# A change to a kernel

A Trainium2 kernel in raw Bass. Each change is traced through the code before it is run; then its result is given, and at the end why.

## The inputs

From the reference program:

~~~python
kernel_name = 'mk_early_fusion_embed_d1_tok_img1024_r4_8ea54d'
~~~

The reference program's inputs, by name, type and shape:

~~~text
x: float32 [8, 3, 224, 224]
x_txt: int32 [8, 512]
L0_tok_W1: float32 [768, 256]
L0_tok_b1: float32 [256]
L0_tok_W2: float32 [256, 256]
L0_tok_b2: float32 [256]
L0_txt_emb_table: float32 [64, 179]
L0_txt_proj_w: float32 [77, 2112]
L0_txt_proj_b: float32 [77]
L0_txt_window: float32 [64]
L0_attn_W_in: float32 [256, 768]
L0_attn_b_in: float32 [768]
L0_attn_short_w: float32 [768, 3]
L0_attn_short_b: float32 [768]
L0_attn_W1: float32 [3, 64]
L0_attn_b1: float32 [64]
L0_attn_f1: float32 [64]
L0_attn_W2: float32 [64, 64]
L0_attn_b2: float32 [64]
L0_attn_f2: float32 [64]
L0_attn_W3: float32 [64, 256]
L0_attn_b3: float32 [256]
L0_attn_filter_bias: float32 [256]
L0_attn_W_out: float32 [256, 256]
L0_attn_b_out: float32 [256]
L0_ffn_ln_gamma: float32 [256]
L0_ffn_ln_beta: float32 [256]
L0_ffn_fc1_q: int32 [256, 1024]
L0_ffn_fc1_scales: float32 [2, 1024]
L0_ffn_fc1_bias: float32 [1024]
L0_ffn_fc2_q: int32 [1024, 256]
L0_ffn_fc2_scales: float32 [8, 256]
L0_ffn_fc2_bias: float32 [256]
~~~

## The kernel

This version passes the check below. Parts that the changes do not touch are left out, as marked.

~~~python
from contextlib import ExitStack
import numpy as np
import concourse.bass as bass
from concourse import mybir
F32 = mybir.dt.float32
F32R = mybir.dt.float32r
I32 = mybir.dt.int32
ALU = mybir.AluOpType
ACT = mybir.ActivationFunctionType
B = 8
NPATCH = 196
NTXT = 512
L = NPATCH + NTXT
D = 256
KP = 768
WID = 3 * D
HID = 64
FF = 1024
V = 64
DEMB = 179
DST = D - DEMB
NF = 64
FR = 1 + NTXT // NF
KF = NF // 2 + 1
T = 118
NT = L // T
NQ = 3
BL = L // NQ
ND = 2 * BL
CH = L // 2
RB = V + FR + 2
EPS = 1e-5
SMALL = dict(ident=128, b1=2, fbias=2, gamma=2, beta=2, fb1=8, gate=30, signs=2, iota_col=1)
MAGIC = 1.5 * 2.0 ** 23
SIN_C = (6.28125, 0.0019350051879882812, 3.019916e-07)
PARTS = ((0, 0), (0, 1), (1, 0))
def bc(ap, axis, n):
    ap = ap.unsqueeze(axis)
    shape = list(ap.shape)
    shape[axis] = n
    return ap.broadcast_to(shape)
class Semaphores:
    def __init__(self, sem):
# ... lines 44 to 71 left out
        self.kt_ready = sem("kt_ready")
        self.kt_done = sem("kt_done")
        self.kraw_ready = sem("kraw_ready")
        self.kraw_done = sem("kraw_done")
        self.kf_steps = sem("kf_steps")
        self.dft_split = sem("dft_split")
        self.rows_split = sem("rows_split")
        self.win_split = sem("win_split")
        self.fc1_split = sem("fc1_split")
        self.fc1_raw = sem("fc1_raw")
        self.fc1_bias = sem("fc1_bias")
        self.fc1_fold = sem("fc1_fold")
        self.fc2_raw = sem("fc2_raw")
        self.fc2_split = sem("fc2_split")
        self.gbias_done = sem("gbias_done")
        self.pwr_const = sem("pwr_const")
        self.h1_ready = sem("h1_ready")
        self.h1_done = sem("h1_done")
        self.onehot_done = sem("onehot_done")
        self.h_ready = sem("h_ready")
        self.h_done = sem("h_done")
        self.hb_done = sem("hb_done")
        self.st1_done = sem("st1_done")
        self.mv1_done = sem("mv1_done")
        self.va1_done = sem("va1_done")
        self.rs1_done = sem("rs1_done")
        self.ln1_done = sem("ln1_done")
        self.xt_ready = sem("xt_ready")
        self.xt_hi = sem("xt_hi")
        self.xt_done = sem("xt_done")
        self.u_ready = sem("u_ready")
        self.u_first = sem("u_first")
        self.u_tap1 = sem("u_tap1")
        self.u_done = sem("u_done")
        self.u_edge = sem("u_edge")
        self.v_done = sem("v_done")
        self.vt_ready = sem("vt_ready")
        self.vt_hi = sem("vt_hi")
        self.vt_done = sem("vt_done")
        self.vf_ready = sem("vf_ready")
        self.vf_done = sem("vf_done")
        self.far_done = sem("far_done")
        self.pw_done = sem("pw_done")
        self.y_ready = sem("y_ready")
        self.y_done = sem("y_done")
        self.o_ready = sem("o_ready")
        self.h2_done = sem("h2_done")
        self.st2_done = sem("st2_done")
        self.mv2_done = sem("mv2_done")
        self.va2_done = sem("va2_done")
        self.rs2_done = sem("rs2_done")
        self.ln2_done = sem("ln2_done")
        self.coef_done = sem("coef_done")
        self.r_done = sem("r_done")
        self.res_done = sem("res_done")
        self.zt_ready = sem("zt_ready")
        self.zt_hi = sem("zt_hi")
        self.zt_done = sem("zt_done")
        self.f1_ready = sem("f1_ready")
        self.f1_done = sem("f1_done")
        self.at_lo_first = sem("at_lo_first")
        self.at_lo = sem("at_lo")
        self.f2_ready = sem("f2_ready")
        self.ob_done = sem("ob_done")
def program(nc, a, out):
    with ExitStack() as ctx:
        def sb(name, shape, dt=F32):
            return ctx.enter_context(nc.sbuf_tensor(name, shape, dt))
        def sem(name):
            return ctx.enter_context(nc.semaphore(name))
        bk = ctx.enter_context(nc.psum_tensor("banks", [128, 8, 512], F32))
        up_bank = lambda u: (7, 4, 5, 6)[u % 4] if u < 8 else (5, 6, 7)[(u - 8) % 3]
        down_bank = lambda t: (7, 4, 5)[t // 2]
        small = sb("small", [128, sum(SMALL.values())])
        w1 = sb("w1", [128, KP // 128, D])
        w2 = sb("w2", [128, 2, D])
        win = sb("win", [128, 2, 2, WID], F32R)
        gbias = sb("gbias", [128, 6, 3])
        wout = sb("wout", [128, 2, D])
        biases = sb("biases", [T, 2, D])
        fc1 = sb("fc1", [128, 2, 2, FF], F32R)
        fc2 = sb("fc2", [128, 2, 8, D], F32R)
        dft = sb("dft", [T, 2, 2, 4, T], F32R)
        idft = sb("idft", [T, 4, BL])
        kf = sb("kf", [T, 2, NQ, 2, D])
        rowb = sb("rowb", [RB, 2, D], F32R)
        mhalf = sb("mhalf", [T, 2 * NT])
# ... lines 159 to 163 left out
        xt = sb("xt", [128, 2, 2, L + 2], F32R)
        uc_all = sb("uc", [128, 6 * L])
        with nc.sbuf_tensor("vt", [T, 2, 2, NQ, D], F32R) as vt:
            pass
        xf1 = sb("xf1", [T, 2, NQ, D])
        xp = sb("xp", [128, KP // 128, NPATCH])
        frame_consts = sb("frame_consts", [128, (4 - 2) * NQ * D - KP // 128 * NPATCH])
        xf0 = sb("xf0", [T, 2, NQ, D])
        vf_all = sb("vf", [128, 4 * NQ * D])
        h2 = sb("h2", [T, NT, D])
        res = sb("res", [T, NT, D])
        with nc.sbuf_tensor("proj", [128, KF, DST], F32) as proj:
            pass
        zt = sb("zt", [128, 2, 2, L], F32R)
        with nc.sbuf_tensor("setup", [128, 2 * 8 * CH], F32) as setup_all:
            pass
        at = sb("at", [128, 2, 8, CH], F32R)
        full = sb("full", [128, 2, CH])
        st = sb("st", [T, NT, 6])
        dif = sb("dif", [T, NT, 2])
        mv1 = sb("mv1", [T, NT, 2])
        va1 = sb("va1", [T, NT])
        rs1 = sb("rs1", [T, NT])
        mv2 = sb("mv2", [T, NT, 2])
        va2 = sb("va2", [T, 2, NT])
        rs2 = sb("rs2", [T, 2, NT])
        coef = sb("coef", [T, 2, NT])
        at_column, view = 0, {}
        for name, width in SMALL.items():
            view[name] = small[:, at_column:at_column + width]
            at_column += width
        ident, b1, fbias, gamma, beta, fb1 = (view[n] for n in ("ident", "b1", "fbias", "gamma", "beta", "fb1"))
        gate = view["gate"].rearrange("p (m n) -> p m n", m=6)
        sgn = view["signs"][0:T, :]
        iotap = view["iota_col"][0:V, :]
        bout, fb2 = biases[:, 0, :], biases[:, 1, :]
        ids = ids_all[0:V, 0:NTXT].bitcast(I32)
        rowe = ids_all[V:V + FR, :].rearrange("p (b c) -> p b c", b=B)
        h = h_all[0:T, :].rearrange("p (t c) -> p t c", t=NT)
        vf = vf_all[0:T, :].rearrange("p (j r q c) -> p j r q c", j=2, r=2, q=NQ)
        yt = vf_all[:, NT * D:NT * D + 2 * L].rearrange("p (h t) -> p h t", h=2)
        ta = h2[:, :, :].rearrange("p (r q) c -> p r q c", r=2)
        tb = ln[:, :, :].rearrange("p (r q) c -> p r q c", r=2)
        uc = uc_all[:, :].rearrange("p (m t) -> p m t", m=6)
        xf = (xf0, xf1)
        far = uc_all[0:T, 2 * L:2 * L + 8 * D].rearrange("p (j a b q c) -> p j a b q c", j=2, a=2, b=2, q=1)
        frames_in = frame_consts[0:NF, 0:V + 2 * KF + 1]
        iotar, dftw, wnd = frames_in[:, 0:V], frames_in[:, V:V + 2 * KF], frames_in[:, V + 2 * KF:V + 2 * KF + 1]
        ln_all = ln[:, :, :].rearrange("p t c -> p (t c)")
        enc = ln_all[0:36, 0:2 * DST].rearrange("p (g o) -> p g o", g=2)
        hidden = ln_all[0:HID + 1, 2 * DST:2 * DST + HID + D + 2]
        fw2, fw3, ffreq = hidden[:, 0:HID], hidden[:, HID:HID + D], hidden[0:HID, HID + D:HID + D + 2]
        first = h2[0:4, :, :].rearrange("p t c -> p (t c)")[:, 0:L + HID]
        pet, fw1 = first[:, 0:L], first[:, L:L + HID]
        ohf = setup_all[0:NF, 0:FR * B * V].rearrange("p (f v) -> p f v", v=V)
        quant = setup_all[:, 0:2 * FF].bitcast(I32)
        scale = setup_all[:, 2 * FF:4 * FF]
        idf = ids[:, 0:FR * B]
        sqv = uc_all[:, 0:36 * 2 * KF].rearrange("p (g k) -> p g k", g=36)
        mag = h_all[:, 0:36 * KF].rearrange("p (g k) -> p g k", g=36)
        root, inv = sqv[:, :, 0:KF], sqv[:, :, KF:2 * KF]
        fh1 = uc_all[0:HID + 1, 36 * 2 * KF:36 * 2 * KF + L]
        fh2 = uc_all[0:HID + 1, 36 * 2 * KF + L:36 * 2 * KF + 2 * L]
        ang = vf_all[0:HID, 0:L].rearrange("p (c t) -> p c t", c=2)
        turns = vf_all[0:HID, L:2 * L].rearrange("p (c t) -> p c t", c=2)
        win_raw = vf_all[:, 2 * WID:4 * WID].rearrange("p (k n) -> p k n", k=2)
        dft_raw = ln_all[:, 2 * D:2 * D + 8 * T]
        row_raw = setup_all[0:RB, FR * B * V:FR * B * V + D]
        oht_raw = setup_all[V:RB, FR * B * V + D:FR * B * V + D + L]
        fc1_raw = scale.rearrange("p (k n) -> p k n", k=2)
        decay = res[:, :, :]
        krt = h2[:, :, :].rearrange("p (r q) c -> p r q c", r=2)
        text_loads = [(idf, a["ids_frames"]), (frames_in, a["frame_consts"])]
        filter_loads = [(first, a["filter_first"]), (hidden, a["filter_hidden"])]
        spectrum_loads = [(dft_raw, a["dft"]), (decay, a["decay"])]
        up_loads = [(small[:], a["small"]), (w1[:], a["w1"]), (w2[:], a["w2"]), (win_raw, a["win"])]
        proj_loads = [(proj[0:V], a["proj"]), (proj[V:2 * V], a["proj"])]
        raw_loads = [(row_raw, a["rows"]), (oht_raw, a["interp"])]
        mat_loads = [(idft[:], a["idft"]), (wout[:], a["wout"]),
                     (biases[:].rearrange("p a c -> p (a c)"), a["biases"].partition_broadcast(T))]
        TEXT, FILTER, SPECTRUM = 16 * len(text_loads), 16 * len(filter_loads), 16 * len(spectrum_loads)
        UP, PROJ = 16 * len(up_loads), 16 * len(proj_loads)
        RAW, MATS = 16 * len(raw_loads), 16 * len(mat_loads)
        PARTS_K = 3
        s = Semaphores(sem)
        block = ctx.enter_context(nc.Block())
        out_v = out.rearrange("b (t p) c -> b p t c", p=T)
        @block.sync
        def _(sp):
# ... lines 253 to 277 left out
            def step(i, back):
                if back:
                    c = i - 1
                    for j in range(3):
                        sp.wait_ge(s.ob_done, 3 * c + j + 1)
                        sp.dma_start(out_v[c, :, 2 * j:2 * j + 2, :] if isinstance(c, int)
                                     else out_v[bass.ds(c, 1), :, 2 * j:2 * j + 2, :].rearrange("b p t c -> (b p) t c"),
                                     res[:, 2 * j:2 * j + 2, :]).then_inc(s.out_done, 16)
            def prefetch_ids(i):
                n = i + 1
                sp.wait_ge(s.onehot_done, 3 * i + 1)
                sp.dma_start(ids, a["ids"][n] if isinstance(n, int) else
                             a["ids"][bass.ds(n, 1)].rearrange("b p t -> (b p) t")).then_inc(s.ids_in, 16)
            def prefetch_x(i):
                n = i + 1
                sp.wait_ge(s.vf_ready, 6 * i + 6)
                sp.dma_start(xp[:], a["x"][n] if isinstance(n, int) else
                             a["x"][bass.ds(n, 1)].rearrange("b p k t -> (b p) k t")).then_inc(s.xp_in, 16)
            prefetch_ids(0)
# ... lines 297 to 305 left out
        def _(pe):
            mm = nc.tensor.matmul
            def spectrum(ready, copied, i, j, bank0):
                for part in range(3):
                    n = 3 * j + part
                    if n >= 4:
                        pe.wait_ge(copied, 6 * i + n - 3)
                    bank = bk[0:T, bank0(n), :]
                    pieces = [(part, bank, 0, 2)] if part < 2 else [(0, bank[:, 0:D], 2, 3), (1, bank[:, D:2 * D], 2, 3)]
                    for p, dst, q0, q1 in pieces:
                        for r in range(2):
                            for wp, xq in PARTS:
                                o = mm(dst, dft[:, wp, r, 2 * j + p, :],
                                       vt[:, xq, r, q0:q1, :].rearrange("p q c -> p (q c)"),
                                       start=(r == 0 and (wp, xq) == PARTS[0]), stop=(r == 1 and (wp, xq) == PARTS[-1]))
                    o.then_inc(ready, 1)
            def patches_up(i):
                pe.wait_ge(s.xp_in, 16 * i + 16)
                for m in range(2):
                    for k in range(KP // 128):
                        o = mm(bk[:, 0, m * NPATCH:(m + 1) * NPATCH], w1[:, k, m * 128:(m + 1) * 128], xp[:, k, :],
                               start=(k == 0), stop=(k == KP // 128 - 1))
                    o.then_inc(s.h1_ready, 1)
            def rows(i):
                pe.wait_ge(s.onehot_done, 3 * i + 3)
                pe.wait_ge(s.h2_done, 3 * i)
                for t in range(NT):
# ... lines 333 to 336 left out
                    mm(dst, oht[:, t * T:(t + 1) * T], rowb[:, 0, :], start=True, stop=False)
                    for k in range(2 if n else 0):
                        mm(dst[0:n], h1t[:, k, t * T:t * T + n], w2[:, k, :], start=False, stop=False)
                    o = mm(dst, oht[:, t * T:(t + 1) * T], rowb[:, 1, :], start=False, stop=True)
                    if t % 2:
                        o.then_inc(s.h_ready, 1)
            def turn_pair(j, bank):
                for t in range(2):
                    for k in range(2):
                        o = nc.tensor.transpose(bk[:, bank, k * BL + t * T:k * BL + (t + 1) * T],
                                                ln[:, 2 * j + t, k * 128:(k + 1) * 128], ident[0:T, 0:T])
                return o
            def turn_front(i):
                for j in range(3):
                    pe.wait_ge(s.ln1_done, 6 * i + 2 * j + 2)
                    if j:
                        pe.wait_ge(s.h_done, 3 * i + j)
                    turn_pair(j, j).then_inc(s.xt_ready, 1)
            def gates(i):
                for u in range(12):
                    c, m = u // 6, (4, 5, 2, 3, 0, 1)[u % 6]
                    pe.wait_ge(s.xt_done, 3 * i + 2 + c)
                    if u == 0:
                        pe.wait_ge(s.h_done, 3 * i + 3)
                    if u == 3:
                        pe.wait_ge(s.xt_done, 3 * i + 3)
                    if u >= 4:
                        pe.wait_ge(s.u_done, 12 * i + u - 3)
                    for k in range(2):
                        for wp, xq in PARTS:
                            o = mm(bk[:, (3 + u) % 4, 0:CH + 2], win[:, wp, k, m * 128:(m + 1) * 128],
                                   xt[:, xq, k, c * CH:c * CH + CH + 2],
                                   start=(k == 0 and (wp, xq) == PARTS[0]), stop=(k == 1 and (wp, xq) == PARTS[-1]))
                    o.then_inc(s.u_ready, 1)
            def turn_v(i):
                for q in range(NQ):
                    pe.wait_ge(s.v_done, 2 * i + 1 + (q > 0))
                    pe.wait_ge(s.u_done, 12 * i + 9 + q)
                    for r in range(2):
                        for k in range(2):
                            t = 2 * q + r
                            o = nc.tensor.transpose(bk[0:T, (3 + q) % 4, r * D + k * 128:r * D + (k + 1) * 128],
                                                    uc[:, 4 + k, t * T:(t + 1) * T], ident)
                    o.then_inc(s.vt_ready, 1)
            def inverse(i, j):
                if j == 0:
                    pe.wait_ge(s.vf_done, 6 * i + 5)
                pe.wait_ge(s.pw_done, 24 * i + 12 * j + 12)
                for q in range(NQ):
                    for k in range(2):
                        for f in (2 * j, 2 * j + 1):
                            o = mm(bk[:, q, k * BL:(k + 1) * BL], xf[j][:, f % 2, q, k * 128:(k + 1) * 128],
                                   idft[:, f, :], start=(f == 0 and k == 0), stop=(f == 3),
                                   skip_group_check=True)
                    if j == 1:
                        o.then_inc(s.y_ready, 1)
            def output(i):
                for j in range(3):
                    pe.wait_ge(s.y_done, 6 * i + 2 * j + 2)
                    for t in (2 * j, 2 * j + 1):
                        for k in range(2):
                            o = mm(bk[0:T, (3 + j) % 4, (t % 2) * D:(t % 2 + 1) * D],
                                   yt[:, k, t * T:(t + 1) * T], wout[:, k, :], start=(k == 0), stop=(k == 1))
                    o.then_inc(s.o_ready, 1)
            def turn_back(c):
                pe.wait_ge(s.ob_done, 3 * c)
                pe.wait_ge(s.f1_done, 16 * c)
                for j in range(3):
                    pe.wait_ge(s.ln2_done, 6 * c + 2 * j + 2)
                    turn_pair(j, 4 + j).then_inc(s.zt_ready, 1)
            def up(c, lo, hi):
                for u in range(lo, hi):
                    ch, m = u // 8, u % 8
                    pe.wait_ge(s.zt_done, 3 * c + 2 + ch)
                    if u == 3:
                        pe.wait_ge(s.zt_done, 3 * c + 3)
                    if u in (8, 9):
                        pe.wait_ge(s.f1_done, 16 * c + u - 1)
                    elif u == 10:
                        pe.wait_ge(s.ob_done, 3 * c + 1)
                    elif u >= 4:
                        pe.wait_ge(s.f1_done, 16 * c + u - (3 if u < 8 else 2))
                    for k in range(2):
                        for wp, xq in PARTS:
                            o = mm(bk[:, up_bank(u), 0:CH], fc1[:, wp, k, m * 128:(m + 1) * 128],
                                   zt[:, xq, k, ch * CH:(ch + 1) * CH],
                                   start=(k == 0 and (wp, xq) == PARTS[0]), stop=(k == 1 and (wp, xq) == PARTS[-1]))
                    o.then_inc(s.f1_ready, 1)
            def down(c, lo, hi):
                for t in range(lo, hi):
                    if t % 3 == 0:
                        pe.wait_ge(s.at_lo_first, 2 * c + 2)
                        pe.wait_ge(s.at_lo, 14 * c + 8 * (t // 3) + 6)
                    for k in range(8):
                        for ap, wq in PARTS:
                            o = mm(bk[0:T, down_bank(t), (t % 2) * D:(t % 2 + 1) * D],
                                   at[:, ap, k, (t % 3) * T:(t % 3 + 1) * T], fc2[:, wq, k, :],
                                   start=(k == 0 and (ap, wq) == PARTS[0]), stop=(k == 7 and (ap, wq) == PARTS[-1]))
                    if t % 2:
                        o.then_inc(s.f2_ready, 1)
            def step(i, front, back):
                c = i - 1
                if front:
                    pe.wait_ge(s.h2_done, 3 * i - 1)
                    patches_up(i)
                if back:
                    turn_back(c)
                if front:
                    rows(i)
                if back:
                    up(c, 0, 6)
                if front:
                    turn_front(i)
                if back:
                    up(c, 6, 8)
                if front:
                    gates(i)
                if back:
                    down(c, 0, 1)
                if front:
                    turn_v(i)
                if back:
                    down(c, 1, 2)
                if front:
                    spectrum_v(i, 0)
                if back:
                    down(c, 2, 3)
                    up(c, 8, 13)
                if front:
                    spectrum_v(i, 1)
                if back:
                    up(c, 13, 16)
                if front:
                    inverse(i, 0)
                if back:
                    down(c, 3, 5)
# ... lines 473 to 477 left out
            def spectrum_v(i, j):
                pe.wait_ge(s.vt_done, 3 * i + 3)
                pe.wait_ge(s.u_done, 12 * i + 12)
                spectrum(s.vf_ready, s.vf_done, i, j, lambda n: (2 + n) % 4)
# ... lines 482 to 547 left out
        def _(act):
            A = nc.scalar.activation
            def spectrum_out(n, bank, done):
                j, part = n // 3, n % 3
                bank = bk[0:T, bank, :].rearrange("p (x c) -> p x c", x=2)
                A(vf[:, j, part, 0:2, :] if part < 2 else vf[:, j, :, 2, :], bank, ACT.Copy).then_inc(done, 1)
            for dst, src in filter_loads:
                act.dma_start(dst, src).then_inc(s.loads_filter, 16)
            for dst, src in spectrum_loads:
                act.dma_start(dst, src).then_inc(s.loads_spectrum, 16)
            def sine(c):
                act.wait_ge(s.reduced, c + 1)
                A((fh1 if c < 2 else fh2)[0:HID, (c % 2) * CH:(c % 2 + 1) * CH], ang[:, c % 2, :], ACT.Sin
                  ).then_inc(s.sin_done, 1)
            def patches(i):
                act.wait_ge(s.h_ready, 3 * i)
                act.wait_ge(s.h1_ready, 2 * i + 2)
                for m in range(2):
                    A(h1t[:, m, 0:NPATCH], bk[:, 0, m * NPATCH:(m + 1) * NPATCH], ACT.Silu, bias=b1[:, m:m + 1]
                      ).then_inc(s.h1_done, 1)
            def rows(i):
                act.wait_ge(s.h2_done, 3 * i)
                for j in range(3):
                    act.wait_ge(s.h_ready, 3 * i + j + 1)
                    A(h[:, 2 * j:2 * j + 2, :], bk[0:T, 1 + j, :], ACT.Copy).then_inc(s.h_done, 1)
            def xt_high(i):
                act.wait_ge(s.u_ready, 12 * i)
                for j in range(3):
                    act.wait_ge(s.xt_ready, 3 * i + j + 1)
                    A(xt[:, 0, :, 2 + j * BL:2 + (j + 1) * BL],
                      bk[:, j, 0:2 * BL].rearrange("p (k t) -> p k t", k=2), ACT.Copy).then_inc(s.xt_hi, 1)
            def last_tap(i, back):
                act.wait_ge(s.y_done, 6 * i)
                for u in range(12):
                    ch, m = u // 6, (4, 5, 2, 3, 0, 1)[u % 6]
                    act.wait_ge(s.u_ready, 12 * i + u + 1)
                    A(uc[:, m, ch * CH:(ch + 1) * CH], bk[:, (3 + u) % 4, 2:CH + 2], ACT.Identity,
                      scale=gate[:, m, 3:4], bias=gbias[:, m, 0:1]).then_inc(s.u_first, 1)
                    if back and u % 2:
                        residue(i - 1, u // 2)
            def vt_high(i):
                act.wait_ge(s.vf_ready, 6 * i)
                for q in range(NQ):
                    act.wait_ge(s.vt_ready, 3 * i + q + 1)
                    A(vt[:, 0, :, q, :], bk[0:T, (3 + q) % 4, :].rearrange("p (r c) -> p r c", r=2), ACT.Copy
                      ).then_inc(s.vt_hi, 1)
            def spectrum_v(i, j):
                if j == 0:
                    act.wait_ge(s.pw_done, 24 * i)
                    act.wait_ge(s.o_ready, 3 * i)
                for n in range(3 * j, 3 * j + 3):
                    act.wait_ge(s.vf_ready, 6 * i + n + 1)
                    spectrum_out(n, (2 + n) % 4, s.vf_done)
            def square(g):
                act.wait_ge(s.stft, g + 1)
                A(sqv[:, 6 * g:6 * g + 6, :], bk[:, g, 0:12 * KF].rearrange("p (g k) -> p g k", g=6), ACT.Square
                  ).then_inc(s.squares, 1)
            act.wait_ge(s.memsets, 4)
            sine(0)
            sine(1)
            square(0)
            square(1)
            square(2)
            sine(2)
            square(3)
            sine(3)
            square(4)
            square(5)
            act.wait_ge(s.sums, 1)
            A(root, mag, ACT.Sqrt).then_inc(s.roots, 1)
            act.wait_ge(s.loads_up, UP)
            patches(0)
            act.wait_ge(s.enc_ready, 2)
            for g in range(2):
                A(enc[:, g, :], bk[0:36, 2 + g, 0:DST], ACT.Copy).then_inc(s.enc_done, 1)
            act.wait_ge(s.win_split, 2)
            for n in range(6):
                act.wait_ge(s.kraw_ready, n + 1)
                spectrum_out(n, 4 + n % 4, s.kraw_done)
            rows(0)
            xt_high(0)
            act.wait_ge(s.gbias_done, 6)
            last_tap(0, False)
            vt_high(0)
            act.wait_ge(s.kf_steps, 12)
            spectrum_v(0, 0)
            spectrum_v(0, 1)
            def silu(c, lo, hi):
                for u in range(lo, hi):
                    bank = bk[:, up_bank(u), 0:CH]
                    act.wait_ge(s.f1_ready, 16 * c + u + 1)
                    if u in (2, 3):
                        act.wait_ge(s.at_lo_first, 2 * c + u - 1)
                    else:
                        act.wait_ge(s.at_lo, 14 * c + max(u - 3, 0))
                    A(full[:, u % 2, :], bank, ACT.Silu, bias=fb1[:, u % 8:u % 8 + 1])
                    A(at[:, 0, u % 8, :], bank, ACT.Silu, bias=fb1[:, u % 8:u % 8 + 1]).then_inc(s.f1_done, 1)
            def residue(c, t):
                if t == 0:
                    act.wait_ge(s.coef_done, 2 * c + 2)
                    act.wait_ge(s.out_done, 48 * c)
                A(res[:, t, :], h2[:, t, :], ACT.Identity, scale=coef[:, 0, t:t + 1], bias=coef[:, 1, t:t + 1]
                  ).then_inc(s.r_done, 1)
            def zt_high(c):
                act.wait_ge(s.f1_ready, 16 * c)
                for j in range(3):
                    act.wait_ge(s.zt_ready, 3 * c + j + 1)
                    A(zt[:, 0, :, j * BL:(j + 1) * BL], bk[:, 4 + j, 0:2 * BL].rearrange("p (k t) -> p k t", k=2),
                      ACT.Copy).then_inc(s.zt_hi, 1)
            def step(i, front, back):
# ... lines 658 to 671 left out
                if front:
                    last_tap(i, back)
                elif back:
                    for t in range(NT):
                        residue(c, t)
# ... lines 677 to 692 left out
        def _(dve):
            v = nc.vector
            v.memset(uc_all[HID:HID + 1, 36 * 2 * KF:36 * 2 * KF + 2 * L], 1.0).then_inc(s.memsets, 1)
            for p in range(2):
                v.memset(xt[:, p, :, 0:2].bitcast(F32), 0.0).then_inc(s.memsets, 1)
            def split(hi, lo, src, done, n):
                v.tensor_copy(hi, src).then_inc(done, 1)
                dve.wait_ge(done, n + 1)
                v.tensor_tensor(lo, src, hi.bitcast(F32), ALU.subtract).then_inc(done, 1)
# ... lines 702 to 704 left out
            for p in range(3):
                v.tensor_tensor(ohf[:, p * third:(p + 1) * third, :], bc(idf[:, p * third:(p + 1) * third], 2, V),
                                bc(iotar, 1, third), ALU.is_equal).then_inc(s.onehot_frames, 1)
            dve.wait_ge(s.loads_filter, FILTER)
            for c in range(4):
# ... lines 710 to 757 left out
            G = lambda n: gate[:, :, n:n + 1]
# ... lines 759 to 770 left out
            def filter_spectrum():
                dve.wait_ge(s.kraw_done, 6)
                for j in range(2):
                    re, im = vf[:, j, 0], vf[:, j, 1]
                    v.tensor_copy(kf[:, j, 0, 0, :], re[:, 0, :]).then_inc(s.kf_steps, 1)
                    v.tensor_copy(kf[:, j, 0, 1, :], im[:, 0, :]).then_inc(s.kf_steps, 1)
                    for d in (1, 2):
                        v.scalar_tensor_tensor(out=kf[:, j, d, 0, :], in0=im[:, d - 1, :], scalar=sgn[:, 1:2],
                                               in1=re[:, d, :], op0=ALU.mult, op1=ALU.add).then_inc(s.kf_steps, 1)
                        v.scalar_tensor_tensor(out=kf[:, j, d, 1, :], in0=re[:, d - 1, :], scalar=sgn[:, 0:1],
                                               in1=im[:, d, :], op0=ALU.mult, op1=ALU.add).then_inc(s.kf_steps, 1)
            def onehot(i):
                dve.wait_ge(s.ids_in, 16 * i + 16)
                dve.wait_ge(s.h_ready, 3 * i)
                v.tensor_scalar(oht[0:V, NPATCH:L], ids, iotap[:, 0:1], None, ALU.is_equal
                                ).then_inc(s.onehot_done, 1)
                src = rowe[:, i, :] if isinstance(i, int) else \
                    rowe[:, bass.ds(i, 1), :].rearrange("p b c -> p (b c)")
                split(rowb[V:V + FR, 0, DEMB:D], rowb[V:V + FR, 1, DEMB:D], src, s.onehot_done, 3 * i + 1)
# ... lines 790 to 802 left out
            def norm2(c):
                dve.wait_ge(s.res_done, c)
                moments(c, mv2, s.st2_done, s.mv2_done)
                v.tensor_scalar(va2[:, 0, :], mv2[:, :, 1], EPS, None, ALU.add).then_inc(s.va2_done, 1)
                v.tensor_scalar(va2[:, 1, :], mv2[:, :, 1], 1.0 + EPS, EPS * EPS, ALU.mult, ALU.add
                                ).then_inc(s.va2_done, 1)
            def apply2(c):
                dve.wait_ge(s.rs2_done, c + 1)
                v.tensor_scalar(coef[:, 0, :], rs2[:, 0, :], 1.0, None, ALU.add).then_inc(s.coef_done, 1)
                v.scalar_tensor_tensor(out=coef[:, 1, :], in0=mv2[:, :, 0], scalar=-1.0, in1=rs2[:, 0, :],
                                       op0=ALU.mult, op1=ALU.mult).then_inc(s.coef_done, 1)
                dve.wait_ge(s.xt_ready, 3 * c + 3)
                for t in range(NT):
                    v.tensor_scalar(ln[:, t, :], h2[:, t, :], mv2[:, t, 0:1], rs2[:, 1, t:t + 1],
                                    ALU.subtract, ALU.mult).then_inc(s.ln2_done, 1)
            def norm1(i):
                for t in range(NT):
                    dve.wait_ge(s.h_done, 3 * i + t // 2 + 1)
                    v.bn_stats(st[:, t, :], h[:, t, :]).then_inc(s.st1_done, 1)
                moments(i, mv1, s.st1_done, s.mv1_done)
                v.tensor_scalar(va1[:], mv1[:, :, 1], EPS, None, ALU.add).then_inc(s.va1_done, 1)
            def apply1(i):
                dve.wait_ge(s.rs1_done, i + 1)
                dve.wait_ge(s.zt_ready, 3 * i)
                dve.wait_ge(s.ln2_done, 6 * i)
                for t in range(NT):
                    v.tensor_scalar(ln[:, t, :], h[:, t, :], mv1[:, t, 0:1], rs1[:, t:t + 1],
                                    ALU.subtract, ALU.mult).then_inc(s.ln1_done, 1)
            def at_low(c):
                for u in range(2):
                    dve.wait_ge(s.f1_done, 16 * c + u + 1)
                    v.tensor_tensor(at[:, 1, u, :], full[:, u, :], at[:, 0, u, :].bitcast(F32), ALU.subtract
                                    ).then_inc(s.at_lo_first, 1)
            def xt_low(i):
                for j in range(3):
                    dve.wait_ge(s.xt_hi, 3 * i + j + 1)
                    cols = slice(2 + j * BL, 2 + (j + 1) * BL)
                    v.tensor_tensor(xt[:, 1, :, cols], bk[:, j, 0:2 * BL].rearrange("p (k t) -> p k t", k=2),
                                    xt[:, 0, :, cols].bitcast(F32), ALU.subtract).then_inc(s.xt_done, 1)
            def zt_low(c):
                for j in range(3):
                    dve.wait_ge(s.zt_hi, 3 * c + j + 1)
                    cols = slice(j * BL, (j + 1) * BL)
                    v.tensor_tensor(zt[:, 1, :, cols], bk[:, 4 + j, 0:2 * BL].rearrange("p (k t) -> p k t", k=2),
                                    zt[:, 0, :, cols].bitcast(F32), ALU.subtract).then_inc(s.zt_done, 1)
            def vt_low(i):
                for q in range(NQ):
                    dve.wait_ge(s.vt_hi, 3 * i + q + 1)
                    v.tensor_tensor(vt[:, 1, :, q, :], bk[0:T, (3 + q) % 4, :].rearrange("p (r c) -> p r c", r=2),
                                    vt[:, 0, :, q, :].bitcast(F32), ALU.subtract).then_inc(s.vt_done, 1)
            def taps(i):
                for u in range(12):
                    ch, m = u // 6, (4, 5, 2, 3, 0, 1)[u % 6]
                    dst = uc[:, m, ch * CH:(ch + 1) * CH]
                    dve.wait_ge(s.u_first, 12 * i + u + 1)
                    v.scalar_tensor_tensor(out=dst, in0=bk[:, (3 + u) % 4, 1:CH + 1], scalar=gate[:, m, 2:3],
                                           in1=dst, op0=ALU.mult, op1=ALU.add).then_inc(s.u_tap1, 1)
                    dve.wait_ge(s.u_tap1, 12 * i + u + 1)
                    v.scalar_tensor_tensor(out=dst, in0=bk[:, (3 + u) % 4, 0:CH], scalar=gate[:, m, 1:2],
                                           in1=dst, op0=ALU.mult, op1=ALU.add).then_inc(s.u_done, 1)
                    if u == 5:
                        dve.wait_ge(s.u_done, 12 * i + 6)
                        v.tensor_tensor(uc[:, :, 0:2], uc[:, :, 0:2], gbias[:, :, 1:3], ALU.subtract
                                        ).then_inc(s.u_edge, 1)
            def product(i, j, d):
                base = 24 * i + 12 * j + (0, 4, 9)[d]
                if d == 0:
                    dve.wait_ge(s.vf_done, 6 * i + 3 + 3 * j)
                if d == 0 and j == 0:
                    dve.wait_ge(s.y_ready, 3 * i)
                    dve.wait_ge(s.res_done, i)
                    dve.wait_ge(s.xt_ready, 3 * i + 3)
                nq = NQ - d
                x = xf[j][:, :, d:NQ, :]
                if d < 2:
                    t0 = x if d == 0 else ta[:, :, 0:nq, :]
                    t1 = tb[:, :, 0:nq, :]
                    for part, t in ((0, t0), (1, t1)):
                        if d and part == 1:
                            dve.wait_ge(s.pw_done, base)
                        v.tensor_tensor(t, bc(vf[:, j, part, 0:nq, :], 1, 2), bc(kf[:, j, d, :, :], 2, nq), ALU.mult
                                        ).then_inc(s.pw_done, 1)
                    n = 2
                    dve.wait_ge(s.pw_done, base + n)
                else:
                    t0, t1 = far[:, j, 0], far[:, j, 1]
                    n = 0
                    dve.wait_ge(s.far_done, 4 * i + 2 * j + 2)
                if d:
                    v.tensor_tensor(x, x, t0, ALU.add).then_inc(s.pw_done, 1)
                    n += 1
                    dve.wait_ge(s.pw_done, base + n)
                v.tensor_tensor(x[:, 0], x[:, 0], t1[:, 1], ALU.subtract).then_inc(s.pw_done, 1)
                v.tensor_tensor(x[:, 1], x[:, 1], t1[:, 0], ALU.add).then_inc(s.pw_done, 1)
                dve.wait_ge(s.pw_done, base + n + 2)
            def finish(c, j):
                dve.wait_ge(s.f2_ready, 3 * c + j + 1)
                if j == 0:
                    dve.wait_ge(s.res_done, c + 1)
                rows = res[:, 2 * j:2 * j + 2, :].rearrange("p t c -> p (t c)")
                v.scalar_tensor_tensor(out=rows, in0=bk[0:T, down_bank(2 * j), :], scalar=0.5, in1=rows,
                                       op0=ALU.mult, op1=ALU.add).then_inc(s.ob_done, 1)
            def gate_y(i):
                dve.wait_ge(s.u_done, 12 * i + 12)
                dve.wait_ge(s.u_edge, i + 1)
                for q in range(NQ):
                    dve.wait_ge(s.y_ready, 3 * i + q + 1)
                    for k in range(2):
                        v.scalar_tensor_tensor(out=yt[:, k, q * BL:(q + 1) * BL], in0=bk[:, q, k * BL:(k + 1) * BL],
                                               scalar=fbias[:, k:k + 1], in1=uc[:, k, q * BL:(q + 1) * BL],
                                               op0=ALU.add, op1=ALU.mult).then_inc(s.y_done, 1)
            def residual(i):
                for j in range(3):
                    dve.wait_ge(s.o_ready, 3 * i + j + 1)
                    if j == 0:
                        dve.wait_ge(s.hb_done, i + 1)
                        dve.wait_ge(s.res_done, i)
                    v.tensor_tensor(h2[:, 2 * j:2 * j + 2, :], bk[0:T, (3 + j) % 4, :].rearrange(
                        "p (t c) -> p t c", t=2), h[:, 2 * j:2 * j + 2, :], ALU.add).then_inc(s.h2_done, 1)
                    dve.wait_ge(s.h2_done, 3 * i + j + 1)
                    for t in (2 * j, 2 * j + 1):
                        v.bn_stats(st[:, t, :], h2[:, t, :]).then_inc(s.st2_done, 1)
            def step(i, front, back):
                c = i - 1
                if front:
                    onehot(i)
# ... lines 929 to 986 left out
        def _(pool):
            g = nc.gpsimd
            g.memset(oht[:].bitcast(F32), 0.0).then_inc(s.memsets, 1)
            pool.wait_ge(s.loads_up, UP)
            g.tensor_copy(win[:, 0], win_raw).then_inc(s.win_split, 1)
            pool.wait_ge(s.win_split, 1)
            g.tensor_tensor(win[:, 1], win_raw, win[:, 0].bitcast(F32), ALU.subtract).then_inc(s.win_split, 1)
            pool.wait_ge(s.pwr_const, 2)
            pool.wait_ge(s.loads_mats, MATS)
            def far_product(i, j):
                pool.wait_ge(s.vf_done, 6 * i + 3 + 3 * j)
                for part in range(2):
                    g.tensor_tensor(far[:, j, part], bc(vf[:, j, part, 0:1, :], 1, 2), bc(kf[:, j, 2, :, :], 2, 1),
                                    ALU.mult).then_inc(s.far_done, 1)
            def at_low(c, lo, hi):
                for u in range(lo, hi):
                    pool.wait_ge(s.f1_done, 16 * c + u + 1)
                    g.tensor_tensor(at[:, 1, u % 8, :], full[:, u % 2, :], at[:, 0, u % 8, :].bitcast(F32),
                                    ALU.subtract).then_inc(s.at_lo, 1)
            def step(i, front, back):
                c = i - 1
                if back:
                    pool.wait_ge(s.va2_done, 2 * i)
                    g.tensor_tensor(rs2[:].rearrange("p a t -> p (a t)"), va2[:].rearrange("p a t -> p (a t)"),
                                    mhalf[:], ALU.pow).then_inc(s.rs2_done, 1)
                if front:
                    pool.wait_ge(s.va1_done, i + 1)
                    g.tensor_tensor(rs1[:], va1[:], mhalf[:, 0:NT], ALU.pow).then_inc(s.rs1_done, 1)
                if back:
                    at_low(c, 2, 8)
                if front:
                    for ch in range(2):
                        pool.wait_ge(s.u_done, 12 * i + 6 * ch + 4)
                        pool.wait_ge(s.u_edge, i + 1)
                        vv = uc[:, 4:6, ch * CH:(ch + 1) * CH]
                        g.tensor_tensor(vv, vv, uc[:, 2:4, ch * CH:(ch + 1) * CH], ALU.mult
                                        ).then_inc(s.v_done, 1)
                if back:
                    pool.wait_ge(s.r_done, 6 * i)
                    g.tensor_tensor(res[:], res[:], bc(fb2, 1, NT), ALU.add).then_inc(s.res_done, 1)
                if front:
                    far_product(i, 0)
                if back:
                    at_low(c, 8, 13)
                if front:
                    far_product(i, 1)
                if back:
                    at_low(c, 13, 16)
                if front:
                    pool.wait_ge(s.ln1_done, 6 * i + 6)
                    g.tensor_tensor(h, h, bc(bout, 1, NT), ALU.add).then_inc(s.hb_done, 1)
            pool.wait_ge(s.fc1_fold, 2)
            g.tensor_copy(fc1[:, 0], fc1_raw).then_inc(s.fc1_split, 1)
            pool.wait_ge(s.fc1_split, 1)
            g.tensor_tensor(fc1[:, 1], fc1_raw, fc1[:, 0].bitcast(F32), ALU.subtract).then_inc(s.fc1_split, 1)
            pool.wait_ge(s.kf_steps, 12)
            step(0, True, False)
            pool.wait_ge(s.fc2_raw, 1)
            g.tensor_copy(fc2[:, 0].rearrange("p a n -> p (a n)"), scale).then_inc(s.fc2_split, 1)
            pool.wait_ge(s.fc2_split, 1)
            g.tensor_tensor(fc2[:, 1].rearrange("p a n -> p (a n)"), scale,
                            fc2[:, 0].rearrange("p a n -> p (a n)").bitcast(F32), ALU.subtract
                            ).then_inc(s.fc2_split, 1)
            step(1, True, True)
            with pool.Fori(2, B) as i:
                step(i, True, True)
            step(B, False, True)
def constants():
    f64 = np.float64
    n = np.arange(NF, dtype=f64)
    k = np.arange(KF, dtype=f64)
    w = 2.0 * np.pi * n[:, None] * k[None, :] / NF
    stft = np.concatenate([np.cos(w), -np.sin(w)], axis=1)
    t = np.arange(L, dtype=np.float32) / np.float32(L - 1)
    phase = np.float32(1e-4) * (np.float32(2.0 * np.pi) * np.arange(L, dtype=np.float32) / np.float32(L))
    features = np.stack([t, np.cos(phase), -np.sin(phase), np.ones_like(t)])[:, ::-1]
    delta = np.abs(np.linspace(np.log(0.01) / 0.3, np.log(0.01) / 1.5, D).astype(np.float32))
    decay = np.exp(-t[:, None] * delta[None, :])[::-1].reshape(NT, T, D).transpose(1, 0, 2)
    f = np.arange(BL, dtype=f64)
    th = np.pi * (2 * f[None, :] + 1) * np.arange(BL, dtype=f64)[:, None] / ND
    fwd = np.stack([np.cos(th), -np.sin(th)], axis=0).reshape(2, 2, T, 2, T)
    dft = fwd.transpose(2, 1, 3, 0, 4).reshape(T, 8 * T)
    inv = np.stack([np.cos(th), -np.sin(th)], axis=0) * (2.0 / ND)
    idft = inv.reshape(2, BL, 2, T).transpose(3, 2, 0, 1).reshape(T, 4, BL)
    sg = (-1.0) ** np.arange(T)
    coord = np.clip((np.arange(NTXT) + 0.5) * (FR / NTXT) - 0.5, 0.0, FR - 1.0)
    i0 = np.floor(coord).astype(int)
    i1 = np.minimum(i0 + 1, FR - 1)
# ... lines 1075 to 1081 left out
    c = dict(stft_mat=stft, features=features, decay=decay, dft=dft, idft=idft,
             signs=np.stack([sg, -sg], axis=1), interp=rows, ident=np.eye(128),
             iota_row=np.tile(np.arange(V), (NF, 1)), iota_col=np.arange(V)[:, None])
# ... lines 1085 to 1118 left out
def kernel(**inputs):
    import concourse.bacc as bacc
    from concourse.bass_utils import run_bass_kernel_spmd
    nc = bacc.Bacc("TRN2", target_bir_lowering=False, num_devices=1)
    data = layout({k: np.asarray(v) for k, v in inputs.items()})
    arrays = {"in_" + k: v for k, v in data.items()}
    aps = {k: nc.dram_tensor("in_" + k, v.shape, mybir.dt.from_np(v.dtype), kind="ExternalInput").ap()
           for k, v in data.items()}
    out = nc.dram_tensor("out", (B, L, D), F32, kind="ExternalOutput").ap()
    program(nc, aps, out)
    r = run_bass_kernel_spmd(nc, [arrays], core_ids=[0])
    return r.results[0]["out"]
~~~

## The check

Each version is built for the chip and then run in the instruction-level simulator with its race detector on. The run must end, and the outputs must be finite and agree with the reference within bounds. A version can fail by a data race, a semaphore race, a deadlock, NaN or inf, wrong values, a read of memory that it has not written, or a refusal by the build. The simulator fills memory that was never written with NaN and refuses most reads of bytes that still belong to an earlier tile.

## Change 1, to the kernel above

~~~diff
--- before.py
+++ after.py
@@ -110,6 +110,7 @@
         self.vt_done = sem("vt_done")
         self.vf_ready = sem("vf_ready")
         self.vf_done = sem("vf_done")
+        self.near_done = sem("near_done")
         self.far_done = sem("far_done")
         self.pw_done = sem("pw_done")
         self.y_ready = sem("y_ready")
@@ -206,6 +207,7 @@
         tb = ln[:, :, :].rearrange("p (r q) c -> p r q c", r=2)
         uc = uc_all[:, :].rearrange("p (m t) -> p m t", m=6)
         xf = (xf0, xf1)
+        near = uc_all[0:T, 2 * L:2 * L + 4 * D].rearrange("p (b q c) -> p b q c", b=2, q=2)
         far = uc_all[0:T, 2 * L:2 * L + 8 * D].rearrange("p (j a b q c) -> p j a b q c", j=2, a=2, b=2, q=1)
         frames_in = frame_consts[0:NF, 0:V + 2 * KF + 1]
         iotar, dftw, wnd = frames_in[:, 0:V], frames_in[:, V:V + 2 * KF], frames_in[:, V + 2 * KF:V + 2 * KF + 1]
@@ -381,7 +383,7 @@
             def inverse(i, j):
                 if j == 0:
                     pe.wait_ge(s.vf_done, 6 * i + 5)
-                pe.wait_ge(s.pw_done, 24 * i + 12 * j + 12)
+                pe.wait_ge(s.pw_done, 23 * i + 12 * j + 12 - j)
                 for q in range(NQ):
                     for k in range(2):
                         for f in (2 * j, 2 * j + 1):
@@ -424,10 +426,13 @@
                     o.then_inc(s.f1_ready, 1)
             def down(c, lo, hi):
                 for t in range(lo, hi):
-                    if t % 3 == 0:
-                        pe.wait_ge(s.at_lo_first, 2 * c + 2)
-                        pe.wait_ge(s.at_lo, 14 * c + 8 * (t // 3) + 6)
+                    if t == 0:
+                        pe.wait_ge(s.f1_done, 16 * c + 5)
                     for k in range(8):
+                        if t == 0 and k < 2:
+                            pe.wait_ge(s.at_lo_first, 2 * c + k + 1)
+                        elif t % 3 == 0:
+                            pe.wait_ge(s.at_lo, 14 * c + 8 * (t // 3) + k - 1)
                         for ap, wq in PARTS:
                             o = mm(bk[0:T, down_bank(t), (t % 2) * D:(t % 2 + 1) * D],
                                    at[:, ap, k, (t % 3) * T:(t % 3 + 1) * T], fc2[:, wq, k, :],
@@ -593,7 +598,7 @@
                       ).then_inc(s.vt_hi, 1)
             def spectrum_v(i, j):
                 if j == 0:
-                    act.wait_ge(s.pw_done, 24 * i)
+                    act.wait_ge(s.pw_done, 23 * i)
                     act.wait_ge(s.o_ready, 3 * i)
                 for n in range(3 * j, 3 * j + 3):
                     act.wait_ge(s.vf_ready, 6 * i + n + 1)
@@ -865,7 +870,7 @@
                         v.tensor_tensor(uc[:, :, 0:2], uc[:, :, 0:2], gbias[:, :, 1:3], ALU.subtract
                                         ).then_inc(s.u_edge, 1)
             def product(i, j, d):
-                base = 24 * i + 12 * j + (0, 4, 9)[d]
+                base = 23 * i + 12 * j + (0, 4, 9 - j)[d]
                 if d == 0:
                     dve.wait_ge(s.vf_done, 6 * i + 3 + 3 * j)
                 if d == 0 and j == 0:
@@ -875,15 +880,19 @@
                 nq = NQ - d
                 x = xf[j][:, :, d:NQ, :]
                 if d < 2:
-                    t0 = x if d == 0 else ta[:, :, 0:nq, :]
+                    t0 = x if d == 0 else ta[:, :, 0:nq, :] if j == 0 else near
                     t1 = tb[:, :, 0:nq, :]
                     for part, t in ((0, t0), (1, t1)):
+                        if (j, d, part) == (1, 1, 0):
+                            continue
                         if d and part == 1:
                             dve.wait_ge(s.pw_done, base)
                         v.tensor_tensor(t, bc(vf[:, j, part, 0:nq, :], 1, 2), bc(kf[:, j, d, :, :], 2, nq), ALU.mult
                                         ).then_inc(s.pw_done, 1)
-                    n = 2
+                    n = 2 - (j == 1 and d == 1)
                     dve.wait_ge(s.pw_done, base + n)
+                    if (j, d) == (1, 1):
+                        dve.wait_ge(s.near_done, i + 1)
                 else:
                     t0, t1 = far[:, j, 0], far[:, j, 1]
                     n = 0
@@ -1030,6 +1039,9 @@
                     at_low(c, 8, 13)
                 if front:
                     far_product(i, 1)
+                    pool.wait_ge(s.pw_done, 23 * i + 12)
+                    g.tensor_tensor(near, bc(vf[:, 1, 0, 0:2, :], 1, 2), bc(kf[:, 1, 1, :, :], 2, 2), ALU.mult
+                                    ).then_inc(s.near_done, 1)
                 if back:
                     at_low(c, 13, 16)
                 if front:
~~~

### Trace

1. Hunks in order.
 - New semaphore `near_done`.
 - New view `near`: `uc_all[0:T, 2L:2L+4D]`, shaped (T, 2, 2, D).
 - `inverse`: its `pw_done` target becomes `23i + 12j + 12 - j`.
 - `down`: the two waits at `t % 3 == 0` become an `f1_done` wait at t=0 and per-k waits on `at_lo_first` and `at_lo`. It touches `at` and PSUM banks 7, 4 and 5.
 - ACT `spectrum_v`: waits for `pw_done` 23i.
 - `product`: new base, the j=1, d=1, part 0 multiply skipped, and an added `near_done` wait.
 - Pool `step`: after `far_product(i, 1)`, a `pw_done` wait and a multiply into `near`.

2. `pw_done` count for i=0.
 - j=0, d=0: two multiplies, a subtract and an add give 4.
 - j=0, d=1: two multiplies, the add of t0 and two updates give 9.
 - j=0, d=2: three instructions give 12.
 - j=1, d=0: base 12, ending at 16.
 - j=1, d=1: base 16. The `continue` leaves one multiply, so 17; n=1 and the wait is 17. The add makes 18, with n=2 and wait 18. The two updates give 20.
 - j=1, d=2: base 12+9-1=20, ending at 23.
 The total is 23. For i=7 the bases start at 161 and end at 184 by the same steps. `inverse` waits 23i+12 for j=0 and 23i+23 for j=1, and ACT at i+1 waits 23(i+1). All printed uses agree with the count.

3. Shape and legality of the Pool multiply. `vf[:, 1, 0, 0:2, :]` is (T,2,D) and is broadcast at axis 1 to (T,2,2,D). `kf[:, 1, 1, :, :]` is (T,2,D), broadcast at axis 2 to (T,2,2,D). `near` matches. These are the operands DVE used, now in SBUF on Pool with no PSUM operand. Three free dims also suit the instruction. The DVE add takes `xf1[:, :, 1:3, :]`, also (T,2,2,D).

4. Does `near` destroy `far` values that are still needed? L=708, so `near` is columns 1416 to 2439. In `far` the j stride is 2·2·1·256=1024, so `far[:, 0]` is exactly those columns and `far[:, 1]` is 2440 to 3463. `far[:, 0]` is read by `product(i, 0, 2)`, whose last update brings `pw_done` to 23i+12. Pool waits for `23 * i + 12` before the write. `far[:, 1]`, produced just before, lies outside.

5. Columns 1416 to 2439 are also `uc` m=2 and part of m=3. Their last reader in the iteration is Pool's own `vv` multiply, which reads `uc[:, 2:4]`. Its output feeds `turn_v` through `v_done`, which leads to the spectrum and so to `vf_done`. `gate_y` reads only m=0 and 1, ending at 1415. Next iteration's `last_tap` writes m=2 and 3 after `y_done` 6(i+1). That follows `y_ready` from `inverse(i, 1)`, which waits 23i+23, after the DVE add that reads `near`. The columns are free on both sides.

6. Inputs of the Pool multiply. `far_product(i, 1)` has already waited `vf_done` 6i+6, so all of `vf[:, 1]` is written. Could it be overwritten too soon? `yt` starts at column 1536 of `vf_all`, which is `vf[:, 1]`. `gate_y` writes it on DVE after `y_ready`, and DVE has waited `near_done` i+1 by then. ACT's next `spectrum_v` waits 23(i+1), which also comes after that. `kf` is finished before Pool's first step by `kf_steps` 12.

7. Next `far` write of the same columns: `far_product(i+1, 0)` waits `vf_done` 6i+9. ACT makes those increments only after `pw_done` 23(i+1), so the reader of `near` is done. For i=0 the first `near` write follows `far_product(0, 0)` on the same engine, and also follows DVE's `far_done` wait through `pw_done`.

8. Can Pool's new wait close a cycle? Pool stops after `far_product(i, 1)` until `product(i, 0, 2)` ends. That product needs `vf_done` 6i+3 and `far_done` 4i+2, both made earlier in Pool's program, plus `y_ready` 3i, `res_done` i and `xt_ready` 3i+3.
 What Pool holds back is `at_low(c, 13, 16)` and `hb_done`. `down` at t=3 needs the last `at_lo` values, but PE issues it after `inverse(i, 0)`, which already waits 23i+12. `finish(c, 1)` therefore could not precede `product(i, 0)` in the passing version. `up` at u=15 needs only `f1_done` 16c+13, and `silu(12)` needs `at_lo` 14c+9, from u=10, before the stop. `silu(15)` needs `at_lo` 14c+12, from u=13, which follows `far_product(i, 1)` and so already lay behind `vf_done` 6i+6. DVE's step body is partly unseen, so its order is judged only from these constraints. No cycle appears.

9. `down`, t=0, operands. k=0 waits `at_lo_first` 2c+1 and k=1 waits 2c+2, the DVE writes of u=0 and 1. k=2 waits `at_lo` 14c+1 and k=7 waits 14c+6. Pool's at_low for u raises `at_lo` to u-1, so k=2 matches u=2 and k=7 matches u=7. Each low half waits `f1_done` u+1 first, so the high half is ordered too. For c=7 the offsets 14, 98 and 112 behave the same.

10. `down`, t=3: k=0 waits 14c+8+0-1=14c+7, the value after u=8. k=4 waits 14c+11, after u=12, and k=7 waits 14c+14, after u=15. t=1, 2, 4 and 5 follow on PE with all eight slots already waited for.

11. Bank safety, since the old `at_lo` wait also implied all silu reads. t=0 and 1 write bank 7. Its chunk 0 users are u=0 and 4, and `f1_done` 16c+5 is silu(4) complete. Meanwhile silu 5, 6 and 7 read banks 4, 5 and 6. t=2 writes bank 4, last read by u=5, covered by k=7 of t=0. t=3 writes bank 4 while u=8 and later use only 5, 6 and 7. t=4 writes bank 5, last used by u=14, and t=3 has waited 14c+14 by then. Nothing collides.

12. Could splitting the waits break accumulation? The order on PE is unchanged, and no other matmul enters between the k steps. The Trainium skill's PSUM page says PSUM writes land in issue order and a `first_mm` clears bits, not data. t=1 starts in bank 7 after t=0 has finished, so t=0's sums stay.

13. `at` reuse: silu(8) overwrites slot 0 after `f1_ready` of u=8, issued behind `down(c, 2, 3)`. The Trainium skill's TensorE page states matmuls complete in program order, so the earlier reads are over.

14. Space: `near` is a view and adds no SBUF bytes; one more semaphore is small against the 256 on the core, of which some are reserved.

15. Weighing: the riskiest new access is Pool's write of `near` over `far[:, 0]`, closed by `pool.wait_ge(s.pw_done, 23 * i + 12)`. Next is bank 7 at t=0, closed by `pe.wait_ge(s.f1_done, 16 * c + 5)`. Residual doubt lies in unseen users of the counters and in the unseen step orders. The forecast is that it passes.

Verdict before the run: it passes the check (chance of passing: 89 in 100).

### Result

The version passed the check.

## Why change 1 passed

A near version failed with a data race:

~~~text
PsumBankConflict: PSUM bank conflict (core 0): Activation READ(banks) and the earlier PE WRITE(banks) both use PSUM bank 7, partitions 0-31, and nothing orders them: the earlier instruction is PE instruction #3667 and engine Activation is only synchronized with PE instructions through #3646.
Prior Instruction I-2005 :  PE Matmult out=[dt.float32@banks_set+3584:[[4096, 118], [1, 256]]] in=[dt.float32r@fc2_set:[[4096, 128], [1, 256]], dt.float32r@at_set+2832:[[5664, 128], [1, 118]]] start_tensor_calc=False stop_tensor_calc=False tile_size=(128, 128) tile_position=(0, 0) 
[cut]
~~~

From that version to this one:

~~~diff
--- before.py
+++ after.py
@@ -427,4 +427,6 @@
             def down(c, lo, hi):
                 for t in range(lo, hi):
+                    if t == 0:
+                        pe.wait_ge(s.f1_done, 16 * c + 5)
                     for k in range(8):
                         if t == 0 and k < 2:
~~~

The risk lay in bank 7. `up_bank` gives u=0 and u=4 bank 7, and `down_bank(0)` is also 7. The old `at_lo` wait at t=0, for 14c+6, implied `f1_done` 16c+8, since Pool's `at_low` for u=7 waits on that, so silu(4) had finished reading.

The change lets k=0 of t=0 start on `at_lo_first` 2c+1, which implies only `f1_done` 16c+1. Where no `front` code runs, as in the last step, `step(B, False, True)`, earlier PE waits do not help enough: `up` at u=7 asks for `f1_done` 16c+4, one short. `pe.wait_ge(s.f1_done, 16 * c + 5)` restores the order.

The near version lacks those two lines. The PE write named has output offset 3584 = 7·512, and `at_set+2832` with 2832 = 8·354: the low half, k=0, t=0. Its start and stop flags are both false, which fits. The Activation reader is cut off; likely silu(4). The gap from #3646 to #3667 is 21, which fits 18 matmuls of u=5 to 7 plus three of k=0, if only matmuls are counted and the step is the last one; in a step with `front`, `turn_front(i)` and `gates(i)` put more PE work between.

The rule is in the message and in the Trainium skill's PSUM page: two engines must not use one bank and quadrant at once. The pass settles nothing about the chip.

The trace in hindsight. The forecast was right. Step 11 decided it: bank 7 has the chunk 0 users u=0 and u=4, and `f1_done` 16c+5 is silu(4) complete. The near run supports that step, and step 15 named this line second.

One statement in step 8 is false: it says that `vf_done` 6i+3 and `far_done` 4i+2 are both made earlier in Pool's program. Only `far_done` is made there; ACT raises `vf_done` in `spectrum_out`, and Pool has only waited for it in `far_product(i, 0)`. The conclusion stands, because Pool has passed that wait before it stops. Recounted: `pw_done` adds 12 + 11 = 23; `near` spans columns 1416 to 2439, equal to `far[:, 0]`; `at_lo` reaches u-1, so the per-k waits match.

Step 8 judged cycles with DVE's step order partly unprinted, and step 15 kept a doubt about unseen counter users. The pass settles both for the simulated run: no deadlock, no race and no wrong values. No run of `near` without its `pw_done` wait is shown.

To carry over. When one wait on a late semaphore value is split into finer waits on matmul operands, list what else the old value implied, especially that another engine had finished reading the PSUM bank about to be written, and check that a remaining wait reaches that count.
